# A change to a kernel

A Trainium2 kernel in raw Bass. Each change is traced through the code before it is run; then its result is given, and at the end why.

## The inputs

The reference program's inputs, by name, type and shape:

~~~text
x: float32 [8, 100, 256]
ctx_1024: float32 [8, 361, 256]
L0_attn_Win_f: float32 [1024, 256]
L0_attn_convw_f: float32 [512, 4]
L0_attn_convb_f: float32 [512]
L0_attn_Wx_f: float32 [80, 512]
L0_attn_Wdt_f: float32 [512, 16]
L0_attn_bdt_f: float32 [512]
L0_attn_Alog_f: float32 [512, 32]
L0_attn_Dp_f: float32 [512]
L0_attn_Wout_f: float32 [256, 512]
L0_attn_ln_g_f: float32 [256]
L0_attn_ln_b_f: float32 [256]
L0_attn_Win_b: float32 [1024, 256]
L0_attn_convw_b: float32 [512, 4]
L0_attn_convb_b: float32 [512]
L0_attn_Wx_b: float32 [80, 512]
L0_attn_Wdt_b: float32 [512, 16]
L0_attn_bdt_b: float32 [512]
L0_attn_Alog_b: float32 [512, 32]
L0_attn_Dp_b: float32 [512]
L0_attn_Wout_b: float32 [256, 512]
L0_attn_ln_g_b: float32 [256]
L0_attn_ln_b_b: float32 [256]
L0_attn_Wfuse: float32 [256, 512]
L0_attn_bfuse: float32 [256]
L0_xattn_Wv: float32 [256, 256]
L0_xattn_Wk: float32 [256, 256]
L0_xattn_Wq: float32 [256, 256]
L0_xattn_Wo: float32 [256, 256]
L0_xattn_bo: float32 [256]
L0_ffn_Wg: float32 [256, 8]
L0_ffn_W1: float32 [8, 256, 1024]
L0_ffn_b1: float32 [8, 1024]
L0_ffn_W2: float32 [8, 1024, 256]
L0_ffn_b2: float32 [8, 256]
L0_ffn_Ws1: float32 [256, 1024]
L0_ffn_bs1: float32 [1024]
L0_ffn_Ws2: float32 [1024, 256]
L0_ffn_bs2: float32 [256]
~~~

## The kernel

This version passes the check below. Parts that the changes do not touch are left out, as marked.

~~~python
from contextlib import ExitStack
import numpy as np
import concourse.bass as bass
from concourse import mybir
F32 = mybir.dt.float32
F32R = mybir.dt.float32r
BF16 = mybir.dt.bfloat16
I32 = mybir.dt.int32
U32 = mybir.dt.uint32
ALU = mybir.AluOpType
ACT = mybir.ActivationFunctionType
AX = mybir.AxisListType
P = 128
B, L, D = 8, 100, 256
T = B * L
KD = D // P
DI = 2 * D
CT = DI // P
N = 32
R = D // 16
TAPS = 4
S = 361
# ... lines 23 to 26 left out
HD = D // H
# ... lines 28 to 30 left out
E = 8
# ... lines 32 to 35 left out
Q = 2
BQ = B // Q
TQ = T // Q
DIRS = 2
PADS = 4
CP = 2
# ... lines 42 to 50 left out
SCALED_SLOTS, SB_DECAYS = 2, 2
INFLOW_BANK, DECAY_BANK, ROW_BANK, DTU_BANK = 2, 4, 6, 7
# ... lines 53 to 58 left out
TILES = (PICKS * T - E) // P + E
# ... lines 60 to 62 left out
RW = CW_AT + EA
W_SLOTS, X_SLOTS = 4, 5
LEVELS = (T - 1) // P + 1
# ... lines 66 to 69 left out
ROUTE_CONSTS = 13
KEY_BANK, HEAD_BANK = 7, 6
# ... lines 72 to 84 stand in the diff
def place(i):
    s, n = divmod(i, N)
    d, rest = divmod(s, Q * (CT // CP))
    q, cp = divmod(rest, CT // CP)
    return d, q, cp, n
# ... lines 90 to 97 left out
POOL_STEPS, DVE_STEPS, TURNED_STEPS = counts_of(on_pool), counts_of(on_dve), counts_of(turned_in)
BANK_STEPS = [i + 1 - TURNED_STEPS[i] for i in range(STEPS)]
# ... lines 100 to 119 stand in the diff
    for q in range(Q):
        for d in range(DIRS):
            for k in range(KD):
                jobs.append((("mixT", d, k, q), "v" if k else "a"))
    for h in range(B // 2):
        jobs.append((("fuse", h), "v"))
    for q in range(Q):
        for k in range(KD):
            jobs.append((("xn2T", k, q), "v" if q else "a"))
        for m in range(KD):
            jobs.append((("qT", m, q), "v"))
    for q in range(Q):
        for k in range(KD):
            jobs.append((("xn3T", k, q), "a"))
    return jobs
JOBS = bank_jobs()
JOB = {key: n for n, (key, _) in enumerate(JOBS)}
OWNER = [owner for _, owner in JOBS]
COPIED = [OWNER[:n + 1].count(OWNER[n]) for n in range(len(JOBS))]
def decoder_layer(nc, x, ctxT, winT, wxT, wdtT, woutT, vec, ln_g, ln_b, wfuseT, bfuse,
                  wqT, wkT, wvT, woT, bo, wg, w1, b1, w2, b2, out):
    stack = ExitStack()
    with stack:
        def sb(name, shape, dt=F32, scope=stack):
            return scope.enter_context(nc.sbuf_tensor(name, shape, dt))
        def sem(name):
# ... lines 146 to 152 stand in the diff
        prefer = sb("prefer", [L, E])
        x_tok = sb("x_tok", [L, B, D])
        xn_tok = sb("xn_tok", [L, B, D])
        stats = sb("stats", [L, DIRS * B, 6])
        moments = sb("moments", [L, DIRS * B, 2])
        var_eps = sb("var_eps", [L, DIRS * B])
        std = sb("std", [L, DIRS * B])
# ... lines 160 to 166 stand in the diff
        vec_sb = [sb(f"vec{d}", [P, CT, VEC], scope=mixing) for d in range(DIRS)]
        neg_a = [sb(f"neg_a{d}", [P, CT * N], scope=mixing) for d in range(DIRS)]
        wout_sb = [sb(f"wout{d}", [P, CT, D], scope=mixing) for d in range(DIRS)]
        wfuse_sb = sb("wfuse_sb", [P, DIRS * KD, D], scope=mixing)
        lng_sb = sb("lng_sb", [P, DIRS * KD], scope=mixing)
        lnb_sb = sb("lnb_sb", [P, DIRS * KD], scope=mixing)
        xT = sb("xT", [P, 4, T], scope=mixing)
        mixer = ExitStack()
        dt_sb = [sb(f"dt{d}", [P, CT, T], scope=mixer) for d in range(DIRS)]
        dtu = [sb(f"dtu{d}", [P, CT, T], scope=mixer) for d in range(DIRS)]
        u_sb = [sb(f"u{d}", [P, CT, T], scope=mixer) for d in range(DIRS)]
        gate = [sb(f"gate{d}", [P, CT, T], scope=mixer) for d in range(DIRS)]
        b_parts = [sb(f"b_parts{d}", [96, T], BF16, scope=mixer) for d in range(DIRS)]
        early = ExitStack()
        win_sb = [sb(f"win{d}", [P, KD, 2 * DI], scope=early) for d in range(DIRS)]
        u_pad = [sb(f"u_pad{r}", [P, B, L + TAPS - 1], scope=early) for r in range(PADS)]
# ... lines 183 to 188 stand in the diff
        c_row = [sb(f"c_row{r}", [P, TQ], scope=mixer) for r in range(C_SLOTS)]
        b_row = [sb(f"b_row{r}", [P, TQ], scope=mixer) for r in range(B_SLOTS)]
        sb_decay = [sb(f"sb_decay{r}", [P, W], scope=mixer) for r in range(SB_DECAYS)]
        dtu_tok = [xn_tok[:, r * BQ:(r + 1) * BQ, :] for r in range(2)]
        xT_flat = xT[:].rearrange("p k t -> p (k t)")
        slot_size = BQ * CP * P
        scaled = [xT_flat[0:L, r * slot_size:(r + 1) * slot_size].rearrange("l (b c) -> l b c", b=BQ)
                  for r in range(SCALED_SLOTS)]
        b_tok = xT_flat[0:L, SCALED_SLOTS * slot_size:SCALED_SLOTS * slot_size + DIRS * B * N]
# ... lines 198 to 200 left out
        rows_dram = [nc.dram_tensor(f"rows{d}", [2, N, T], F32, kind="Internal").ap() for d in range(DIRS)]
        mixer.close()
        late = ExitStack()
        mix_tok = [sb(f"mix_tok{d}", [L, B, D], scope=late) for d in range(DIRS)]
        attn = ExitStack()
        xn2T = sb("xn2T", [P, KD, T], scope=attn)
# ... lines 207 to 224 left out
        rows_src = sb("rows_src", [L, B, RW], scope=moe)
        xn3T = sb("xn3T", [P, KD, T], scope=moe)
# ... lines 227 to 229 left out
        before = sb("before", [L, L], scope=moe)
# ... lines 231 to 262 left out
        sums = nc.dram_tensor("sums", [T + P, D], F32, kind="Internal").ap()
        moe.close()
        consts = sem("consts")
        x_in = [sem(f"x_in{q}") for q in range(Q)]
# ... lines 267 to 272 stand in the diff
        shared_in = sem("shared_in")
        route_consts = sem("route_consts")
# ... lines 275 to 298 left out
        soft_ready = sem("soft_ready")
# ... lines 300 to 304 left out
        xn_ready = sem("xn_ready")
# ... lines 306 to 309 left out
        conv_ready = sem("conv_ready")
        u_ready = sem("u_ready")
        log_ready = sem("log_ready")
        dt_ready = sem("dt_ready")
        dtu_ready = sem("dtu_ready")
        log_a_ready = sem("log_a_ready")
        rate_ready = sem("rate_ready")
        neg_a_ready = sem("neg_a_ready")
        diag_ready = sem("diag_ready")
        parts_ready = sem("parts_ready")
        decay_zeroed = sem("decay_zeroed")
# ... lines 321 to 325 left out
        decay_ready = sem("decay_ready")
# ... lines 327 to 368 left out
        cw_ready = sem("cw_ready")
        hid_ready = sem("hid_ready")
# ... lines 371 to 377 stand in the diff
                eng.wait_ge(copied[OWNER[before]], COPIED[before])
        def job_result(eng, key):
            eng.wait_ge(job_done, JOB[key] + 1)
        def job_copied(eng, key):
            eng.wait_ge(copied[OWNER[JOB[key]]], COPIED[JOB[key]])
        def chunk(q):
            return slice(q * TQ, (q + 1) * TQ)
        def pair(h):
            return slice(2 * h, 2 * h + 2)
        def tile(k):
            return slice(k * P, (k + 1) * P)
# ... lines 389 to 399 left out
                eng.wait_ge(pv_done, step - 1)
        def hid_bank(k, ft):
# ... lines 402 to 407 stand in the diff
        @block.sync
        def _(sp):
# ... lines 410 to 415 stand in the diff
            for d in range(DIRS):
                sp.dma_start(wx_sb[d][:], wxT[d].rearrange("(c p) e -> p c e", p=P)).then_inc(mixw_in, 16)
                sp.dma_start(wdt_sb[d][:], wdtT[d]).then_inc(mixw_in, 16)
                sp.dma_start(wout_sb[d][:], woutT[d].rearrange("(c p) e -> p c e", p=P)).then_inc(mixw_in, 16)
# ... lines 420 to 427 stand in the diff
                job_copied(sp, ("x", d, Q - 1))
                sp.dma_start(rows_dram[d][1], c_rows[:]).then_inc(rows_stored, 16)
            def load_row(to, signal, which, i):
                d, q, _, n = place(i)
                sp.dma_start(to[:], rows_dram[d][which, n:n + 1, chunk(q)].rearrange("o t -> (o t)")
                             .partition_broadcast(P)).then_inc(signal, 16)
            def load_b_row(i):
                slot = i // POOL_EVERY % B_SLOTS
                load_row(b_row[slot], b_row_in[slot], 0, i)
# ... lines 437 to 442 stand in the diff
                    sp.wait_ge(product_ready, i - C_SLOTS + 1)
                load_row(c_row[i % C_SLOTS], c_row_in[i % C_SLOTS], 1, i)
# ... lines 445 to 454 left out
            def load_first(to, e, signal):
# ... lines 456 to 458 left out
                sp.dma_start(to[:, B1_AT:WP], b1[at].rearrange("e p f -> p (e f)")).then_inc(signal, 16)
# ... lines 460 to 468 left out
            sp.dma_start(rows_by_slot.rearrange("(k p) w -> p k w", p=P),
                         blank_rows[:].unsqueeze(1).broadcast_to([P, TILES, RW])).then_inc(blanks_stored, 16)
            sp.dma_start(sums[T:T + P], blank_rows[:, 0:D]).then_inc(blanks_stored, 16)
# ... lines 472 to 476 left out
            def load_weights(k):
                r, turn = k % W_SLOTS, k - W_SLOTS + 1
                e = sp.value_load(expert_of[0:1, k:k + 1], min_val=0, max_val=E - 1)
                if turn > 0:
                    sp.wait_ge(tile_silu, FT * turn)
                load_first(w_tile[r], e, w1_in[r])
                if turn > 0:
                    sp.wait_ge(tile_done, turn)
# ... lines 485 to 505 left out
            sp.dma_start(out.rearrange("b l d -> (b l) d"), sums[0:T]).then_inc(out_stored, 16)
            sp.wait_ge(out_stored, 16)
        @block.gpsimd
        def _(pool):
            made = 0
            def fill(t, value):
                nonlocal made
                nc.gpsimd.memset(t, value).then_inc(consts, 1)
                made += 1
                pool.wait_ge(consts, made)
            def where(t, compare, value, base, pattern, step):
                nonlocal made
                nc.gpsimd.affine_select(out=t, in_=t, compare_op=compare, fill=value, base=base, pattern=pattern,
                                        channel_multiplier=step).then_inc(consts, 1)
                made += 1
# ... lines 521 to 552 stand in the diff
                pool.wait_ge(b_row_in[turn % B_SLOTS], 16 * (turn // B_SLOTS + 1))
                if i >= RING:
                    pool.wait_ge(y_summed, i - RING + 1)
                nc.gpsimd.tensor_tensor(states[i % RING][:].rearrange("p (c t) -> p c t", c=CP),
                                        dtu[d][:, cp * CP:(cp + 1) * CP, chunk(q)],
                                        b_row[turn % B_SLOTS][:].unsqueeze(1).broadcast_to([P, CP, TQ]), ALU.mult
                                        ).then_inc(pool_inflow_ready, 1)
            def state_times_c(i):
                pool.wait_ge(c_row_in[i % C_SLOTS], 16 * (i // C_SLOTS + 1))
                pool.wait_ge(scan_done, i + 1)
                st = states[i % RING][:].rearrange("p (c t) -> p c t", c=CP)
                nc.gpsimd.tensor_tensor(st, st, c_row[i % C_SLOTS][:].unsqueeze(1).broadcast_to([P, CP, TQ]),
                                        ALU.mult).then_inc(product_ready, 1)
            pool.wait_ge(dtu_ready, DIRS * CT)
# ... lines 567 to 574 left out
            nc.gpsimd.tensor_tensor(st, st, c_row[last % C_SLOTS][:], ALU.mult).then_inc(product_ready, 1)
# ... lines 576 to 592 left out
            for r in range(2):
                for part in ctx_part[r]:
                    nc.gpsimd.memset(part[:, :, S:].bitcast(F32), 0.0).then_inc(kv_split, 1)
# ... lines 596 to 599 left out
            pool.wait_ge(xn_ready, (1 + DIRS + 1) * B)
# ... lines 601 to 641 left out
            for j in range(PICKS):
                for b in range(B):
                    at = bass.IndirectOffsetOnAxis(ap=slot_idx[:, j * B + b:j * B + b + 1], axis=0)
                    nc.gpsimd.indirect_dma_start(rows_by_slot, at, rows_src[:, b, :], None).then_inc(scattered, 16)
            pool.wait_ge(sums_set, 16 * (B // 2))
            for k in range(TILES):
# ... lines 648 to 651 left out
                nc.gpsimd.indirect_dma_start(sums, at, y_tile[k % 2][:], None, compute_op=ALU.add
                                             ).then_inc(tile_added, 16)
        @block.scalar
        def _(act):
            def root(norm, at):
                act.wait_ge(moments_ready, norm)
                nc.scalar.activation(std[:, at:at + BQ], var_eps[:, at:at + BQ], ACT.Sqrt).then_inc(std_ready, 1)
            def copy_out(key, dst, src, func=ACT.Copy, **how):
                job_result(act, key)
                nc.scalar.activation(dst, src, func, **how).then_inc(copied["a"], 1)
            for q in range(Q):
# ... lines 663 to 669 stand in the diff
                if d * CT + c >= PADS:
                    act.wait_ge(conv_ready, d * CT + c - PADS + 1)
                for q in range(Q):
                    key = ("u", d, c, q)
                    job_result(act, key)
                    nc.scalar.activation(u_sb[d][:, c, chunk(q)], bank(key)[:, 0:TQ], ACT.Identity,
                                         scale=vec_sb[d][:, c, V_TAP + TAPS - 1:V_TAP + TAPS],
                                         bias=vec_sb[d][:, c, V_CONVB:V_CONVB + 1]).then_inc(conv_opened, 1)
                    copy_out(key, u_pad[(d * CT + c) % PADS][:, q * BQ:(q + 1) * BQ, TAPS - 1:],
                             seqs(bank(key)[:, 0:TQ]))
            def silu_u(d, c):
                act.wait_ge(conv_ready, d * CT + c + 1)
                nc.scalar.activation(u_sb[d][:, c, :], u_sb[d][:, c, :], ACT.Silu).then_inc(u_ready, 1)
            def copy_x(d):
                if d:
                    act.wait_ge(parts_ready, d)
                    act.wait_ge(rows_stored, 16 * 2 * d)
                for q in range(Q):
                    key = ("x", d, q)
                    job_result(act, key)
                    nc.scalar.activation(rank_sb[:, chunk(q)], bank(key)[2 * N:2 * N + R, 0:TQ], ACT.Copy
                                         ).then_inc(rank_ready, 1)
                    nc.scalar.activation(b_rows[:, chunk(q)], bank(key)[0:N, 0:TQ], ACT.Copy).then_inc(rows_ready, 1)
# ... lines 693 to 699 stand in the diff
                job_copied(act, ("dt", d, c, Q - 1))
                nc.scalar.activation(e, v, ACT.Abs).then_inc(act_step, 1)
                act.wait_ge(act_step, steps + 1)
                nc.scalar.activation(e, e, ACT.Exp, scale=-1.0).then_inc(act_step, 1)
# ... lines 704 to 734 stand in the diff
                                     ACT.Copy).then_inc(dtu_tok_ready, 1)
            def scale_tokens(i):
                d, q, _, n = place(i)
                turn, s = TURNED_STEPS[i] - 1, i // N
                act.wait_ge(dtu_tok_ready, 2 * (s + 1))
                if turn >= SCALED_SLOTS:
                    act.wait_ge(inflow_turned, turn - SCALED_SLOTS + 1)
                for b in range(BQ):
                    at = (d * B + q * BQ + b) * N + n
                    ins = nc.scalar.activation(scaled[turn % SCALED_SLOTS][:, b, :], dtu_tok[s % 2][:, b, :],
                                               ACT.Identity, scale=b_tok[:, at:at + 1])
                ins.then_inc(scaled_ready, 1)
            def exponents(i, to, signal):
                d, q, cp, n = place(i)
                for j in range(CP):
                    c = cp * CP + j
                    nc.scalar.activation(
                        seqs(to[:, j * TQ:(j + 1) * TQ])[:, :, 1:],
                        seqs(dt_sb[d][:, c, chunk(q)])[:, :, 1:],
                        ACT.Exp, scale=neg_a[d][:, c * N + n:c * N + n + 1]).then_inc(signal, 1)
# ... lines 755 to 758 left out
            def sb_decays(i):
                turn = TURNED_STEPS[i] - 1
                if turn >= SB_DECAYS:
                    act.wait_ge(scan_done, i - TURN_EVERY * SB_DECAYS + 1)
                exponents(i, sb_decay[turn % SB_DECAYS], sb_decay_ready)
            act.wait_ge(b_tok_turned, 1)
            nc.scalar.activation(b_tok, ps[0:L, B_TOK_BANK, 0:DIRS * B * N], ACT.Copy).then_inc(b_tok_ready, 1)
            for h in range(2):
# ... lines 767 to 778 stand in the diff
                    bank_decays(i)
                if i + 3 < STEPS:
                    scale_tokens(i + 3)
                    sb_decays(i + 3)
                s, n = divmod(i, N)
                if s + 1 < SEG and n in COPY_DTU_AT:
                    copy_dtu(s + 1, COPY_DTU_AT.index(n))
            for d in range(DIRS):
                for h in range(B // 2):
                    copy_out(("mix", d, h), mix_tok[d][:, pair(h), :].rearrange("l b d -> l (b d)"),
                             bank(("mix", d, h))[0:L, :])
                    j = d * (B // 2) + h - 2
                    if j >= 0 and j % 2 == 0:
                        root(Q + 1 + j // 2, j // 2 * BQ)
# ... lines 793 to 799 stand in the diff
                    copy_mixed(d, 0, q)
            def high_queries(m, q):
                job_result(act, ("qT", m, q))
                for i in range(PAR):
                    ins = nc.scalar.activation(q_part[i][0][:, m, chunk(q)], bank(("qT", m, q))[:, 0:TQ],
                                               ACT.Identity, scale=par_mask[:, i:i + 1])
# ... lines 806 to 808 left out
            for k in range(KD):
                copy_out(("xn2T", k, 0), xn2T[:, k, chunk(0)], bank(("xn2T", k, 0))[:, 0:TQ])
            root(Q + DIRS * Q + 2, BQ)
# ... lines 812 to 853 left out
            for u in range(UNITS):
# ... lines 855 to 861 left out
                if u == ROWS_AT:
                    act.wait_ge(cwT_done, 1)
                    for q in range(Q):
                        nc.scalar.activation(cwT[:, chunk(q)], ps[0:EA, ROW_BANKS[q], 0:TQ], ACT.Copy
                                             ).then_inc(cwT_ready, 1)
            for q in range(Q):
                act.wait_ge(shared_done, q + 1)
                nc.scalar.activation(shared_sum[:, 1, chunk(q)], ps[:, 4 + 2 * q + 1, 0:TQ], ACT.Copy
                                     ).then_inc(shared_copied[1], 1)
            for k in range(TILES):
                if k >= 2:
                    act.wait_ge(tile_done, k - 1)
                for ft in range(FT):
                    if ft % 4 == 0:
                        act.wait_ge(tile_hid, 2 * k + ft // 4 + 1)
                    nc.scalar.activation(hid_tile[k % 2][:, ft, :],
                                         ps[:, hid_bank(k, ft), ft % 4 * P:(ft % 4 + 1) * P], ACT.Silu,
# ... lines 879 to 893 stand in the diff
                for n, (lhsT, rhs) in enumerate(pairs):
                    mm = nc.tensor.matmul(bank(key)[0:rows, 0:cols], lhsT, rhs, start=(n == 0),
                                          stop=(n == len(pairs) - 1))
                mm.then_inc(job_done, 1)
            def pair_product(key, pairs):
                job_bank_free(pe, key)
                for j in range(2):
                    b = 2 * key[-1] + j
                    for n, (lhsT, rhs) in enumerate(pairs):
                        mm = nc.tensor.matmul(bank(key)[0:L, j * D:(j + 1) * D], lhsT[:, b * L:(b + 1) * L], rhs,
                                              start=(n == 0), stop=(n == len(pairs) - 1))
                mm.then_inc(job_done, 1)
            def three(to, w, x, first, last):
# ... lines 907 to 931 stand in the diff
                for q in range(Q):
                    product(("x", d, q), 2 * N + R, TQ, [
                        (wx_sb[d][:, c, :], u_sb[d][:, c, chunk(q)]) for c in range(CT)])
                pe.wait_ge(rank_ready, Q * (d + 1))
# ... lines 936 to 942 stand in the diff
            pe.wait_ge(parts_ready, DIRS)
            pe.wait_ge(diag_ready, DIRS)
            def b_row_bank(i):
                d, q, _, n = place(i)
# ... lines 947 to 953 stand in the diff
                if s == 0:
                    pe.wait_ge(dtu_ready, CP)
                else:
                    pe.wait_ge(dtu_tok_ready, 2 * s + h)
                for j in range(2):
                    b = q * BQ + 2 * h + j
                    for k in range(CP):
                        mm = nc.tensor.transpose(ps[0:L, at, (j * CP + k) * P:(j * CP + k + 1) * P],
                                                 dtu[d][:, cp * CP + k, b * L:(b + 1) * L], ident[:])
                mm.then_inc(dtu_turned, 1)
            def turn_b():
# ... lines 965 to 971 stand in the diff
                turn = TURNED_STEPS[i] - 1
                pe.wait_ge(scaled_ready, turn + 1)
                if i >= TURN_EVERY:
                    pe.wait_ge(scan_done, i - TURN_EVERY + 1)
                for j in range(CP):
                    for b in range(BQ):
                        mm = nc.tensor.transpose(turned_inflow[:, j * TQ + b * L:j * TQ + (b + 1) * L],
                                                 scaled[turn % SCALED_SLOTS][:, b, tile(j)], ident[0:L, 0:L])
                mm.then_inc(inflow_turned, 1)
            def open_segment(s):
                d, q, cp, _ = place(s * N)
# ... lines 983 to 1002 left out
            for i in range(STEPS + SUM_LAG):
# ... lines 1004 to 1007 left out
                s, n = divmod(i, N)
# ... lines 1009 to 1011 left out
                if behind >= 0:
                    if behind % N == 0:
                        open_segment(behind // N)
                    sum_state(behind)
            pe.wait_ge(y_gated, SEG)
            for d in range(DIRS):
                for h in range(B // 2):
                    pair_product(("mix", d, h), [(u_sb[d][:, c, :], wout_sb[d][:, c, :]) for c in range(CT)])
            for q in range(Q):
# ... lines 1021 to 1027 stand in the diff
                        job_copied(pe, ("mixT", d, k, q))
                for h in range(q * BQ // 2, (q + 1) * BQ // 2):
                    pair_product(("fuse", h), [(xT[:, j, :], wfuse_sb[:, j, :]) for j in range(DIRS * KD)])
            pe.wait_ge(attnw_in, 16 * 4)
# ... lines 1032 to 1038 stand in the diff
                for m in range(KD):
                    product(("qT", m, q), P, TQ, [(wq_sb[:, k, tile(m)], xn2T[:, k, chunk(q)]) for k in range(KD)])
            def keys(b, r, m, at=KEY_BANK):
# ... lines 1042 to 1047 left out
                for k in range(KD):
                    mm = three(ps[:, at, 0:SE], [part[:, k, tile(m)] for part in wk_part],
                               [part[:, k, :] for part in ctx_part[r]], k == 0, k == KD - 1)
                mm.then_inc(k_done, 1)
            def values(b, r, part, at=KEY_BANK):
                if at == KEY_BANK:
                    if part == 0:
                        pe.wait_ge(k_copied, 2 * b + KD)
                    else:
                        pe.wait_ge(v_copied, 2 * b + part)
# ... lines 1058 to 1145 left out
            for k in range(KD):
                job_copied(pe, ("xn2T", k, 1))
            for part in range(2):
                values(0, 0, part, FIRST_VALUES[part])
            queries(1)
            pe.wait_ge(v_copied, 2)
            for m in range(KD):
                job_copied(pe, ("qT", m, 1))
# ... lines 1154 to 1157 left out
            spread_mass(B - 1)
            project_heads(B - 1)
# ... lines 1160 to 1166 stand in the diff
                pe.wait_ge(moew_in, MOEW)
                for b in range(B):
                    for k in range(KD):
                        mm = nc.tensor.matmul(ps[0:L, LOGITS_BANK, b * E:(b + 1) * E], xn3T[:, k, b * L:(b + 1) * L],
# ... lines 1171 to 1288 left out
        def _(dve):
# ... lines 1290 to 1300 left out
            def layer_norm(at, pairs):
# ... lines 1302 to 1314 left out
                for j, (src, dst) in enumerate(pairs):
                    nc.vector.tensor_scalar(dst, src, moments[:, at + j, 0:1], rstd[:, at + j:at + j + 1],
                                            ALU.subtract, ALU.mult).then_inc(xn_ready, 1)
            def norm_x(q, to=xn_tok):
                layer_norm(q * BQ, [(x_tok[:, b, :], to[:, b, 0:D]) for b in range(q * BQ, (q + 1) * BQ)])
            def copy_out(key, dst, src):
                job_result(dve, key)
                nc.vector.tensor_copy(dst, src).then_inc(copied["v"], 1)
            for r in range(PADS):
                nc.vector.memset(u_pad[r][:, :, 0:TAPS - 1], 0.0).then_inc(pad_zeroed, 1)
            for q in range(Q):
                dve.wait_ge(x_in[q], 16)
# ... lines 1327 to 1333 stand in the diff
                                    ).then_inc(mask_ready, 1)
            for d in range(DIRS):
                for c in range(CT):
                    ins = nc.vector.tensor_scalar(diag_d[d][:, c, :], ident[:], vec_sb[d][:, c, V_D:V_D + 1], None,
                                                  ALU.mult)
# ... lines 1339 to 1343 left out
            for d in range(DIRS):
                for c in range(CT):
                    g = d * CT + c
                    dve.wait_ge(conv_opened, Q * (g + 1))
                    for q in range(Q):
                        job_copied(dve, ("u", d, c, q))
                    padded, to = u_pad[g % PADS], seqs(u_sb[d][:, c, :])
                    for k in range(TAPS - 1):
                        tap = vec_sb[d][:, c, V_TAP + k:V_TAP + k + 1]
                        ins = nc.vector.scalar_tensor_tensor(to, padded[:, :, k:k + L], tap, to, ALU.mult, ALU.add)
                        if k < TAPS - 2:
                            step(ins)
                    ins.then_inc(conv_ready, 1)
            for d in range(DIRS):
                dve.wait_ge(rate_ready, d + 1)
# ... lines 1359 to 1369 stand in the diff
                step(nc.vector.tensor_tensor(rows, rows, part[0:N, :], ALU.subtract))
                step(nc.vector.tensor_copy(part_mid[:], rows))
                later(nc.vector.tensor_copy(part[N:2 * N, :], part_mid[:]))
                dve.wait_ge(dve_step, steps)
                nc.vector.tensor_tensor(part[2 * N:3 * N, :], rows, part_mid[:], ALU.subtract
                                        ).then_inc(parts_ready, 1)
            for d in range(DIRS):
                dve.wait_ge(rows_ready, Q * (d + 1))
                job_copied(dve, ("x", d, Q - 1))
                split_rows(b_rows, b_parts[d], 2 * (d + 1))
                for c in range(CT):
                    step_size(d, c)
            for key, _ in JOBS[JOB[("z", DIRS - 1, CT - 1, Q - 1)] - 7:][:8]:
                job_copied(dve, key)
            for slot in (decay, *(t[:] for t in sb_decay)):
                nc.vector.memset(seqs(slot)[:, :, 0:1], 0.0).then_inc(decay_zeroed, 1)
            dve.wait_ge(decay_zeroed, 1 + SB_DECAYS)
            def inflow(i):
                d, q, cp, _ = place(i)
                turn = DVE_STEPS[i] - 1
                dve.wait_ge(b_bank_ready, turn + 1)
# ... lines 1391 to 1396 left out
            def recur(i):
                st = states[i % RING][:]
                if turned_in(i):
                    turn = TURNED_STEPS[i]
                    dve.wait_ge(inflow_turned, turn)
                    dve.wait_ge(sb_decay_ready, CP * turn)
                    if i >= RING:
                        dve.wait_ge(y_summed, i - RING + 1)
                    rates, inflows = sb_decay[(turn - 1) % SB_DECAYS][:], turned_inflow
                else:
# ... lines 1407 to 1410 left out
                    dve.wait_ge(decay_ready, CP * BANK_STEPS[i])
                    rates, inflows = decay, st
                nc.vector.tensor_tensor_scan(st, rates, inflows, 0.0, ALU.mult, ALU.add).then_inc(scan_done, 1)
            def gated(s):
# ... lines 1415 to 1420 stand in the diff
            for i in range(STEPS):
                if i + 1 < STEPS and on_dve(i + 1):
                    inflow(i + 1)
                recur(i)
                s, n = divmod(i, N)
# ... lines 1426 to 1431 left out
            nc.vector.tensor_tensor(st, st, c_row[last % C_SLOTS][:], ALU.mult).then_inc(last_half, 1)
            gated(SEG - 1)
            for d in range(DIRS):
                for q in range(Q):
                    half = range(q * BQ, (q + 1) * BQ)
                    for h in half[::2]:
                        job_copied(dve, ("mix", d, h // 2))
                    layer_norm((d * Q + q) * BQ, [(mix_tok[d][:, b, :], mix_tok[d][:, b, :]) for b in half])
            for q in range(Q):
# ... lines 1441 to 1447 stand in the diff
                x_pair = x_tok[:, pair(h), :].rearrange("l b d -> l (b d)")
                nc.vector.tensor_tensor(x_pair, x_pair, bank(("fuse", h))[0:L, :], ALU.add
                                        ).then_inc(copied["v"], 1)
            dve.wait_ge(bias_added, 1)
            for q in range(Q):
                for h in range(q * BQ // 2, (q + 1) * BQ // 2):
                    add_fused(h)
                job_copied(dve, ("fuse", h))
# ... lines 1456 to 1470 left out
            def copy_values(b, r, part, at=KEY_BANK):
                dve.wait_ge(v_done, 2 * b + (part + 1))
                size, tiles = ((P, (0, 1)), (SL, (2,)))[part]
                for n, kt in enumerate(tiles):
                    to = v_sb[r][0:size, kt].rearrange("p h (c e) -> p h c e", e=HD)[:, :, 0:VW // HD:2, :]
# ... lines 1476 to 1507 left out
            def add_attention(b):
# ... lines 1509 to 1511 left out
                nc.vector.tensor_tensor(x2, x2, ps[0:L, KEY_BANK, 0:D], ALU.add).then_inc(x2_ready, 1)
# ... lines 1513 to 1568 left out
            def second_largest():
# ... lines 1570 to 1572 left out
                nc.vector.tensor_tensor(rt["both"][:], picks[:, 0], picks[:, 1], ALU.add).then_inc(both_ready, 1)
            def weights():
# ... lines 1575 to 1579 left out
                nc.vector.tensor_tensor(rows_src[:, :, CW_AT:CW_AT + E], rt["kept"][:], spread(tk["inv_den"][:], E),
                                        ALU.mult).then_inc(cw_ready, 1)
# ... lines 1582 to 1624 left out
            for q in range(Q):
                dve.wait_ge(shared_done, q + 1)
                nc.vector.tensor_copy(shared_sum[:, 0, chunk(q)], ps[:, 4 + 2 * q, 0:TQ]).then_inc(shared_copied[0], 1)
# ... lines 1628 to 1698 left out
~~~

## The check

Each version is built for the chip and then run in the instruction-level simulator with its race detector on. The run must end, and the outputs must be finite and agree with the reference within bounds. A version can fail by a data race, a semaphore race, a deadlock, NaN or inf, wrong values, a read of memory that it has not written, or a refusal by the build. The simulator fills memory that was never written with NaN and refuses most reads of bytes that still belong to an earlier tile. The race detector takes semaphore waits and drains, with what follows from them, as order. Queue order serves between TensorE's matmuls and transposes, except in the row-tile case below; on another engine it does not order a compute instruction's write after an earlier compute instruction's read, whatever the distance. It also counts as data races, when nothing orders them, two engines on one PSUM bank and 32-partition quadrant, reads included; two matmuls from different row tiles of one tiling mode into one bank and quadrant; and two Pool instructions in which different Q7 cores both read or both write the same 16 partitions, the cores being counted from each operand's start partition. A wait on an engine's compute instruction covers its earlier compute instructions. Most reads of SBUF or PSUM bytes last written under another tensor's name are refused, padding included.

## Change 1, to the kernel above

~~~diff
--- before.py
+++ after.py
@@ -72,13 +72,14 @@
 QUAD = 32
 PAR = QUAD // HD
 VW = 3 * HD
-HEAD_CONSTS = 7
+HEAD_CONSTS = 5
 MASS_AT, PROJECT_AT, KEYS_AT, VALUES_AT = 1, 2, (3, 4), (5, 6)
 QUADS = P // QUAD
 FIRST_KEYS, FIRST_VALUES = (0, 1), (4, 5)
-CONSTS = 12 + E
-TURNS = 4
-MIXW, MOEW = 16 * 11, 16 * 2
+CONSTS = 10 + E
+TURNS = 2
+MIXW, MOEW = 16 * 9, 16 * 2
+FIRST_BANK = 4
 W1_LOADED = 16 * 2
 V_TAP, V_CONVB, V_BDT, V_D, V_ALOG = 0, TAPS, TAPS + 1, TAPS + 2, TAPS + 3
 VEC = TAPS + 3 + N
@@ -100,20 +101,20 @@
 def bank_jobs():
     jobs = []
     for q in range(Q):
-        for d in range(DIRS):
-            for k in range(KD):
-                jobs.append((("xnT", d, k, q), "v" if d else "a"))
-    def channels(name, d, owner):
+        for k in range(KD):
+            jobs.append((("xnT", k, q), "a"))
+    def channel(name, d, c):
+        for q in range(Q):
+            jobs.append(((name, d, c, q), "a"))
+    for d in range(DIRS):
         for c in range(CT):
-            for q in range(Q):
-                jobs.append(((name, d, c, q), owner))
-    for d in range(DIRS):
-        channels("u", d, "a")
+            channel("u", d, c)
     for d in range(DIRS):
         for q in range(Q):
             jobs.append((("x", d, q), "a"))
-        channels("dt", d, "a")
-        channels("z", d, "a")
+        for c in range(CT):
+            channel("dt", d, c)
+            channel("z", d, c)
     for d in range(DIRS):
         for h in range(B // 2):
             jobs.append((("mix", d, h), "a"))
@@ -146,7 +147,6 @@
             return stack.enter_context(nc.semaphore(name))
         ps = stack.enter_context(nc.psum_tensor("ps", [P, 8, BANK], F32))
         ident = sb("ident", [P, P])
-        flip = sb("flip", [L, L])
         head_mask = sb("head_mask", [P, HT])
         par_mask = sb("par_mask", [P, PAR])
         one = sb("one", [P, 1])
@@ -160,7 +160,7 @@
         rstd = sb("rstd", [L, DIRS * B])
         bias_tok = sb("bias_tok", [L, 2, D])
         mixing = ExitStack()
-        row_sel = sb("row_sel", [96, N, P], BF16, scope=mixing)
+        row_sel = sb("row_sel", [96, N], BF16, scope=mixing)
         wx_sb = [sb(f"wx{d}", [P, CT, R + 2 * N], scope=mixing) for d in range(DIRS)]
         wdt_sb = [sb(f"wdt{d}", [R, DI], scope=mixing) for d in range(DIRS)]
         diag_d = [sb(f"diag_d{d}", [P, CT, P], scope=mixing) for d in range(DIRS)]
@@ -183,6 +183,7 @@
         part_mid = sb("part_mid", [N, T], BF16, scope=early)
         c_rows = sb("c_rows", [N, T], scope=early)
         early.close()
+        raw_step = [t[:].rearrange("p b t -> p (b t)")[:, 0:T] for t in u_pad]
         xn_flat = xn_tok[:].rearrange("p b d -> p (b d)")
         rank_sb, b_rows = xn_flat[0:R, 0:T], xn_flat[0:N, T:2 * T]
         states = [sb(f"states{r}", [P, W], scope=mixer) for r in range(RING)]
@@ -267,6 +268,9 @@
         win_in = [sem(f"win_in{d}") for d in range(DIRS)]
         vec_in = sem("vec_in")
         mixw_in = sem("mixw_in")
+        bias_in = sem("bias_in")
+        xT_reversed = sem("xT_reversed")
+        gate_ready = sem("gate_ready")
         attnw_in = sem("attnw_in")
         ctx_in = [sem(f"ctx_in{r}") for r in range(2)]
         moew_in = sem("moew_in")
@@ -371,7 +375,7 @@
         silu_done = sem("silu_done")
         out_ready = sem("out_ready")
         def bank(key):
-            return ps[:, JOB[key] % 8, :]
+            return ps[:, (JOB[key] + FIRST_BANK) % 8, :]
         def job_bank_free(eng, key):
             before = JOB[key] - 8
             if before >= 0:
@@ -402,6 +406,8 @@
             return k % 2 * 4 + ft // 4
         def seqs(ap):
             return ap.rearrange("p (b t) -> p b t", t=L)
+        def reverse(ap):
+            return seqs(ap)[:, :, ::-1]
         def spread(per_token, width):
             return per_token.broadcast_to([L, B, width])
         block = stack.enter_context(nc.Block())
@@ -410,6 +416,8 @@
             for q in range(Q):
                 half = slice(q * BQ, (q + 1) * BQ)
                 sp.dma_start(x_tok[:, half, :], x[half].rearrange("b l d -> l b d")).then_inc(x_in[q], 16)
+            for n, row in enumerate((bfuse, bo)):
+                sp.dma_start(bias_tok[:, n, :], row.partition_broadcast(L)).then_inc(bias_in, 16)
             for d in range(DIRS):
                 sp.dma_start(win_sb[d][:], winT[d].rearrange("(k p) e -> p k e", p=P)).then_inc(win_in[d], 16)
                 sp.dma_start(vec_sb[d][:], vec[d]).then_inc(vec_in, 16)
@@ -420,8 +428,6 @@
             sp.dma_start(wfuse_sb[:], wfuseT.rearrange("(k p) e -> p k e", p=P)).then_inc(mixw_in, 16)
             sp.dma_start(lng_sb[:], ln_g).then_inc(mixw_in, 16)
             sp.dma_start(lnb_sb[:], ln_b).then_inc(mixw_in, 16)
-            sp.dma_start(bias_tok[:, 0, :], bfuse.partition_broadcast(L)).then_inc(mixw_in, 16)
-            sp.dma_start(bias_tok[:, 1, :], bo.partition_broadcast(L)).then_inc(mixw_in, 16)
             for d in range(DIRS):
                 sp.wait_ge(rows_ready, Q * (d + 1))
                 sp.dma_start(rows_dram[d][0], b_rows).then_inc(rows_stored, 16)
@@ -437,6 +443,7 @@
             sp.wait_ge(parts_ready, DIRS)
             job_result(sp, ("z", DIRS - 1, CT - 1, Q - 1))
             sp.wait_ge(rows_stored, 16 * 2 * DIRS)
+            sp.wait_ge(soft_ready, DIRS * CT)
             load_b_row(POOL_AT)
             for i in range(STEPS):
                 if i >= C_SLOTS:
@@ -521,32 +528,20 @@
                 pool.wait_ge(consts, made)
             fill(ident[:], 0.0)
             where(ident[:], ALU.not_equal, 1.0, 0, [[-1, P]], 1)
-            fill(flip[:], 0.0)
-            where(flip[:], ALU.not_equal, 1.0, 1 - L, [[1, L]], 1)
             fill(head_mask[:], HD ** -0.5)
             where(head_mask[:], ALU.is_ge, 0.0, 0, [[-HD, HT]], 1)
             where(head_mask[:], ALU.is_ge, 0.0, HD - 1, [[HD, HT]], -1)
             fill(one[:], 1.0)
             for e in range(E):
                 fill(prefer[:, e:e + 1], float(E - e))
-            pool.wait_ge(mixw_in, MIXW)
-            pool.wait_ge(xn_ready, B)
             fill(row_sel[:], 0.0)
             for part in range(3):
-                where(row_sel[:], ALU.not_equal, 1.0, -part * N, [[-1, N], [0, P]], 1)
+                where(row_sel[:], ALU.not_equal, 1.0, -part * N, [[-1, N]], 1)
             assert made == CONSTS
+            pool.wait_ge(bias_in, 16 * 2)
+            pool.wait_ge(xn_ready, B)
             nc.gpsimd.tensor_tensor(x_tok[:], x_tok[:], bias_tok[:, 0:1, :].broadcast_to([L, B, D]), ALU.add
                                     ).then_inc(bias_added, 1)
-            for d in range(DIRS):
-                for c in range(CT):
-                    g = d * CT + c
-                    pool.wait_ge(soft_ready, g + 1)
-                    nc.gpsimd.tensor_tensor(dt_sb[d][:, c, :], dt_sb[d][:, c, :], dtu[d][:, c, :], ALU.add
-                                            ).then_inc(dt_ready, 1)
-                    pool.wait_ge(dt_ready, g + 1)
-                    pool.wait_ge(u_ready, g + 1)
-                    nc.gpsimd.tensor_tensor(dtu[d][:, c, :], dt_sb[d][:, c, :], u_sb[d][:, c, :], ALU.mult
-                                            ).then_inc(dtu_ready, 1)
             def pool_inflow(i):
                 d, q, cp, _ = place(i)
                 turn = i // POOL_EVERY
@@ -663,7 +658,7 @@
                 root(1 + q, q * BQ)
             for q in range(Q):
                 for k in range(KD):
-                    copy_out(("xnT", 0, k, q), xT[:, k, chunk(q)], bank(("xnT", 0, k, q))[:, 0:TQ])
+                    copy_out(("xnT", k, q), xT[:, k, chunk(q)], bank(("xnT", k, q))[:, 0:TQ])
             act.wait_ge(pad_zeroed, PADS)
             act.wait_ge(vec_in, 16 * DIRS)
             def copy_u(d, c):
@@ -693,7 +688,9 @@
                     copy_out(key, c_rows[:, chunk(q)], bank(key)[N:2 * N, 0:TQ])
             def softplus_parts(d, c):
                 nonlocal steps
-                v, e = gate[d][:, c, :], dtu[d][:, c, :]
+                v, e = raw_step[c], dtu[d][:, c, :]
+                if d:
+                    act.wait_ge(soft_ready, c + 1)
                 for q in range(Q):
                     copy_out(("dt", d, c, q), v[:, chunk(q)], bank(("dt", d, c, q))[:, 0:TQ], ACT.Identity,
                              bias=vec_sb[d][:, c, V_BDT:V_BDT + 1])
@@ -704,31 +701,29 @@
                 act.wait_ge(act_step, steps + 2)
                 steps += 2
                 nc.scalar.activation(dt_sb[d][:, c, :], e, ACT.Ln, bias=1.0).then_inc(log_ready, 1)
-            def gates(d):
+            def copy_gates(d, c):
+                for q in range(Q):
+                    copy_out(("z", d, c, q), gate[d][:, c, chunk(q)], bank(("z", d, c, q))[:, 0:TQ])
+            def silu_gates(d):
+                job_copied(act, ("z", d, CT - 1, Q - 1))
                 for c in range(CT):
-                    act.wait_ge(soft_ready, d * CT + c + 1)
-                    for q in range(Q):
-                        copy_out(("z", d, c, q), gate[d][:, c, chunk(q)], bank(("z", d, c, q))[:, 0:TQ], ACT.Silu)
+                    nc.scalar.activation(gate[d][:, c, :], gate[d][:, c, :], ACT.Silu).then_inc(gate_ready, 1)
             steps = 0
             for g in range(DIRS * CT):
                 copy_u(*divmod(g, CT))
-                if 1 <= g <= DIRS * CT - 2:
+                if g >= 1:
                     silu_u(*divmod(g - 1, CT))
+            silu_u(DIRS - 1, CT - 1)
             nc.scalar.preload_act_table_set("natural_log_exp_and_others")
-            copy_x(0)
             for d in range(DIRS):
                 act.wait_ge(log_a_ready, d + 1)
                 nc.scalar.activation(neg_a[d][:], neg_a[d][:], ACT.Exp).then_inc(rate_ready, 1)
-            for c in range(CT):
-                softplus_parts(0, c)
-            for c in (CT - 2, CT - 1):
-                silu_u(1, c)
-            gates(0)
-            nc.scalar.preload_act_table_set("natural_log_exp_and_others")
-            copy_x(1)
-            for c in range(CT):
-                softplus_parts(1, c)
-            gates(1)
+            act.wait_ge(conv_ready, DIRS * CT)
+            for d in range(DIRS):
+                copy_x(d)
+                for c in range(CT):
+                    softplus_parts(d, c)
+                    copy_gates(d, c)
             def copy_dtu(s, h, at=DTU_BANK):
                 act.wait_ge(dtu_turned, 2 * s + h + 1)
                 nc.scalar.activation(dtu_tok[s % 2][:, pair(h), :].rearrange("l b c -> l (b c)"), ps[0:L, at, :],
@@ -767,12 +762,14 @@
                 copy_dtu(0, h, FIRST_DTU_BANKS[h])
             act.wait_ge(b_tok_ready, 1)
             scale_tokens(0)
-            act.wait_ge(decay_zeroed, 1 + SB_DECAYS)
+            scale_tokens(2)
+            for d in range(DIRS):
+                silu_gates(d)
+            act.wait_ge(neg_a_ready, DIRS)
             act.wait_ge(dt_ready, DIRS * CT)
-            act.wait_ge(neg_a_ready, DIRS)
             sb_decays(0)
+            act.wait_ge(decay_zeroed, 1)
             bank_decays(1)
-            scale_tokens(2)
             sb_decays(2)
             for i in range(1, STEPS, 2):
                 if i > 1:
@@ -793,7 +790,8 @@
             root(Q + DIRS * Q, (DIRS * Q - 1) * BQ)
             def copy_mixed(d, k, q):
                 j, key = d * KD + k, ("mixT", d, k, q)
-                copy_out(key, xT[:, j, chunk(q)], bank(key)[:, 0:TQ], ACT.Identity,
+                turn = reverse if d else seqs
+                copy_out(key, seqs(xT[:, j, chunk(q)]), turn(bank(key)[:, 0:TQ]), ACT.Identity,
                          scale=lng_sb[:, j:j + 1], bias=lnb_sb[:, j:j + 1])
             for q in range(Q):
                 for d in range(DIRS):
@@ -879,15 +877,11 @@
                                          bias=w_tile[k % W_SLOTS][:, B1_AT + ft:B1_AT + ft + 1]).then_inc(tile_silu, 1)
         @block.tensor
         def _(pe):
-            def turned(key, src, how):
+            def turned(key, src):
                 job_bank_free(pe, key)
                 q = key[-1]
                 for b in range(BQ):
-                    to = bank(key)[:, b * L:(b + 1) * L]
-                    if how is order[0]:
-                        mm = nc.tensor.transpose(to, src(q * BQ + b), how)
-                    else:
-                        mm = nc.tensor.matmul(to, src(q * BQ + b), how, start=True, stop=True)
+                    mm = nc.tensor.transpose(bank(key)[:, b * L:(b + 1) * L], src(q * BQ + b), ident[0:L, 0:L])
                 mm.then_inc(job_done, 1)
             def product(key, rows, cols, pairs):
                 job_bank_free(pe, key)
@@ -907,25 +901,25 @@
                 for n, (i, j) in enumerate(((0, 0), (0, 1), (1, 0))):
                     mm = nc.tensor.matmul(to, w[i], x[j], start=(first and n == 0), stop=(last and n == 2))
                 return mm
-            order = (ident[0:L, 0:L], flip[:])
             pe.wait_ge(consts, TURNS)
             for q in range(Q):
                 pe.wait_ge(xn_ready, (q + 1) * BQ)
-                for d in range(DIRS):
-                    for k in range(KD):
-                        turned(("xnT", d, k, q), lambda b: xn_tok[:, b, tile(k)], order[d])
-            def in_product(name, half, d):
-                for c in range(CT):
-                    for q in range(Q):
-                        product((name, d, c, q), P, TQ, [
-                            (win_sb[d][:, k, half * DI + c * P:half * DI + (c + 1) * P],
-                             xT[:, d * KD + k, chunk(q)]) for k in range(KD)])
+                for k in range(KD):
+                    turned(("xnT", k, q), lambda b: xn_tok[:, b, tile(k)])
+            def in_product(name, half, d, c):
+                for q in range(Q):
+                    product((name, d, c, q), P, TQ, [
+                        (win_sb[d][:, k, half * DI + c * P:half * DI + (c + 1) * P],
+                         xT[:, d * KD + k, chunk(q)]) for k in range(KD)])
             for d in range(DIRS):
                 pe.wait_ge(win_in[d], 16)
-                for k in range(KD):
-                    for q in range(Q):
-                        job_copied(pe, ("xnT", d, k, q))
-                in_product("u", 0, d)
+                for q in range(Q):
+                    for k in range(KD):
+                        job_copied(pe, ("xnT", k, q))
+                if d:
+                    pe.wait_ge(xT_reversed, KD * Q)
+                for c in range(CT):
+                    in_product("u", 0, d, c)
             pe.wait_ge(mixw_in, MIXW)
             for d in range(DIRS):
                 pe.wait_ge(u_ready, (d + 1) * CT)
@@ -936,7 +930,7 @@
                 for c in range(CT):
                     for q in range(Q):
                         product(("dt", d, c, q), P, TQ, [(wdt_sb[d][:, tile(c)], rank_sb[:, chunk(q)])])
-                in_product("z", 1, d)
+                    in_product("z", 1, d, c)
             pe.wait_ge(consts, CONSTS)
             for key, _ in JOBS[JOB[("z", DIRS - 1, CT - 1, Q - 1)] - 7:][:8]:
                 job_copied(pe, key)
@@ -947,7 +941,7 @@
                 turn = DVE_STEPS[i] - 1
                 if turn >= 1:
                     pe.wait_ge(inflow_ready, turn)
-                nc.tensor.matmul(ps[:, ROW_BANK, 0:TQ], row_sel[:, n, :], b_parts[d][:, chunk(q)],
+                nc.tensor.matmul(ps[:, ROW_BANK, 0:TQ], row_sel[:, n:n + 1].broadcast_to([96, P]), b_parts[d][:, chunk(q)],
                                  start=True, stop=True).then_inc(b_bank_ready, 1)
             def turn_dtu(s, h, at=DTU_BANK):
                 d, q, cp, _ = place(s * N)
@@ -965,7 +959,7 @@
                 for d in range(DIRS):
                     for b in range(B):
                         mm = nc.tensor.matmul(ps[0:L, B_TOK_BANK, (d * B + b) * N:(d * B + b + 1) * N],
-                                              b_parts[d][:, b * L:(b + 1) * L], row_sel[:, :, 0], start=True,
+                                              b_parts[d][:, b * L:(b + 1) * L], row_sel[:], start=True,
                                               stop=True)
                 mm.then_inc(b_tok_turned, 1)
             def turn_inflow(i):
@@ -1021,7 +1015,7 @@
                 for d in range(DIRS):
                     pe.wait_ge(xn_ready, B + d * B + (q + 1) * BQ)
                     for k in range(KD):
-                        turned(("mixT", d, k, q), lambda b: mix_tok[d][:, b, tile(k)], order[d])
+                        turned(("mixT", d, k, q), lambda b: mix_tok[d][:, b, tile(k)])
             for q in range(Q):
                 for d in range(DIRS):
                     for k in range(KD):
@@ -1032,7 +1026,7 @@
             def turn_x2(q):
                 pe.wait_ge(xn_ready, (1 + DIRS) * B + (q + 1) * BQ)
                 for k in range(KD):
-                    turned(("xn2T", k, q), lambda b: xn_tok[:, b, tile(k)], order[0])
+                    turned(("xn2T", k, q), lambda b: xn_tok[:, b, tile(k)])
             def queries(q):
                 for k in range(KD):
                     job_copied(pe, ("xn2T", k, q))
@@ -1160,7 +1154,7 @@
             for q in range(Q):
                 pe.wait_ge(xn_ready, (1 + DIRS + 1) * B + (q + 1) * BQ)
                 for k in range(KD):
-                    turned(("xn3T", k, q), lambda b: rows_src[:, b, tile(k)], order[0])
+                    turned(("xn3T", k, q), lambda b: rows_src[:, b, tile(k)])
             def logits():
                 for k in range(KD):
                     job_copied(pe, ("xn3T", k, 1))
@@ -1327,7 +1321,9 @@
                 norm_x(q)
             for q in range(Q):
                 for k in range(KD):
-                    copy_out(("xnT", 1, k, q), xT[:, KD + k, chunk(q)], bank(("xnT", 1, k, q))[:, 0:TQ])
+                    job_copied(dve, ("xnT", k, q))
+                    nc.vector.tensor_copy(seqs(xT[:, KD + k, chunk(q)]), reverse(xT[:, k, chunk(q)])
+                                          ).then_inc(xT_reversed, 1)
             dve.wait_ge(vec_in, 16 * DIRS)
             dve.wait_ge(consts, HEAD_CONSTS)
             nc.vector.tensor_reduce(par_mask[:], head_mask[:].rearrange("p (j r) -> p r j", r=PAR), AX.X, ALU.add
@@ -1359,11 +1355,17 @@
                 nc.vector.tensor_scalar(neg_a[d][:], neg_a[d][:], -1.0, None, ALU.mult
                                         ).then_inc(neg_a_ready, 1)
             def step_size(d, c):
-                v, e, l = gate[d][:, c, :], dtu[d][:, c, :], dt_sb[d][:, c, :]
+                v, e, l = raw_step[c], dtu[d][:, c, :], dt_sb[d][:, c, :]
                 dve.wait_ge(log_ready, d * CT + c + 1)
                 step(nc.vector.scalar_tensor_tensor(l, v, 0.0, l, ALU.max, ALU.add))
                 step(nc.vector.tensor_scalar(v, e, 1.0, -1.0, ALU.add, ALU.add))
+                g = d * CT + c + 1
                 nc.vector.tensor_tensor(e, e, v, ALU.subtract).then_inc(soft_ready, 1)
+                dve.wait_ge(soft_ready, g)
+                nc.vector.tensor_tensor(l, l, e, ALU.add).then_inc(dt_ready, 1)
+                dve.wait_ge(dt_ready, g)
+                dve.wait_ge(u_ready, g)
+                nc.vector.tensor_tensor(e, l, u_sb[d][:, c, :], ALU.mult).then_inc(dtu_ready, 1)
             def split_rows(rows, part, stored):
                 step(nc.vector.tensor_copy(part[0:N, :], rows))
                 dve.wait_ge(rows_stored, 16 * stored)
@@ -1415,6 +1417,7 @@
                 d, q, cp, _ = place(s * N)
                 pair_of = slice(cp * CP, (cp + 1) * CP)
                 dve.wait_ge(y_summed, (s + 1) * N)
+                dve.wait_ge(gate_ready, d * CT + (cp + 1) * CP)
                 nc.vector.tensor_tensor(u_sb[d][:, pair_of, chunk(q)], ps[:, 0:CP, 0:TQ], gate[d][:, pair_of, chunk(q)],
                                         ALU.mult).then_inc(y_gated, 1)
             dve.wait_ge(dtu_ready, DIRS * CT)
@@ -1441,7 +1444,8 @@
                 for d in range(DIRS):
                     j, key = d * KD + 1, ("mixT", d, 1, q)
                     job_result(dve, key)
-                    nc.vector.tensor_scalar(xT[:, j, chunk(q)], bank(key)[:, 0:TQ], lng_sb[:, j:j + 1],
+                    turn = reverse if d else seqs
+                    nc.vector.tensor_scalar(seqs(xT[:, j, chunk(q)]), turn(bank(key)[:, 0:TQ]), lng_sb[:, j:j + 1],
                                             lnb_sb[:, j:j + 1], ALU.mult, ALU.add).then_inc(copied["v"], 1)
             def add_fused(h):
                 job_result(dve, ("fuse", h))
~~~

### Trace

1. The diff, in order.
- Constants: HEAD_CONSTS 5, CONSTS 18, TURNS 2, MIXW 144, FIRST_BANK 4.
- `bank_jobs`: four `xnT` jobs instead of eight, all owned by "a"; `dt` and `z` alternate per `c`.
- `flip` goes; `row_sel` becomes [96, N]; `raw_step` is a view of each `u_pad`.
- New semaphores `bias_in`, `xT_reversed`, `gate_ready`; `bank` gains an offset; `reverse` is added.
- SP: bias loads move forward; a `soft_ready` wait comes before the row loads.
- Pool: the `flip` fills and the dt/dtu products go; waits move.
- Activation: raw dt goes to `raw_step`; gates are copied, then SiLU runs in place later; `scale_tokens(2)` moves earlier; the `decay_zeroed` wait becomes 1; mixT copies reverse for d=1.
- PE: transposes only, a new product order, a broadcast stationary operand.
- DVE: reversed copies, the dt/dtu products, a gate wait, reversed mixT copies.

2. Counts. Pool makes ident 2, head_mask 3 (total 5), one (6), prefer 8 (14), row_sel 1+3 (18). This meets TURNS, HEAD_CONSTS and `assert made == CONSTS`. `mixw_in` gets 3 per direction plus wfuse, lng and lnb: 9 DMAs, 144. `bias_in` gets 32, and Pool waits for 32.

3. Do the banks and copy counts still agree? Four jobs vanish at the front and FIRST_BANK adds 4, so every job from ("u",0,0,0) (now n=4, bank 0) keeps its old bank modulo 8. `job_bank_free` looks 8 back, which is the same bank. Activation order: xnT by q,k; u by d,c,q; x; then dt(c,0), dt(c,1), z(c,0), z(c,1). PE issues `dt` then `in_product("z", 1, d, c)` inside the c loop. The two match the list from first job to last, so `copied["a"]` and `job_done` count correctly. "v" now starts at mixT; `xT_reversed` replaces its former xnT increments.

4. The reversal. DVE waits `job_copied(dve, ("xnT", k, q))`, then writes `xT[:, KD + k, chunk(q)]` from the reversed chunk, 4 increments. PE at d=1 waits `xT_reversed, KD * Q` = 4. Source and destination are different rows of xT, so overlap is no issue. Each sequence of 100 reverses on its own, as the flip product did. For mixT d=1 the transposed bank is read reversed into forward xT, once on Activation (k=0) and once on DVE (k=1). A step of -1 along the free dimension is an element step; the Trainium skill's VectorE page counts a step of ±1 as ordinary. Shapes on both sides are [128, 4, 100].

5. Can `raw_step` overwrite live `u_pad` data? Each view is 800 of 824 columns, four slots for c=0..3. Activation waits `conv_ready, DIRS * CT` = 8 before softplus, so the last tap read is done. For d=1 it waits `soft_ready, c + 1`, which DVE raises on `e - v` of (0,c), the last reader of that slot. At c=0 that is 1, at c=3 it is 4. All 800 columns are written by the two `copy_out` calls before Abs, which sits behind `job_copied(act, ("dt", d, c, Q - 1))`. The `act_step` waits order Exp and Ln; `log_ready` hands v, e and l to DVE.

6. Who overlays the early space? `states`, `c_row`, `b_row` and `sb_decay` share it with `u_pad`, `win_sb`, `part_mid` and `c_rows`.
- SP loads rows after parts_ready 2, the last z result, rows_stored 64 and soft_ready 8, which covers every old reader, the new `raw_step` reads included.
- Pool inflow waits dtu_ready 8 and `b_row_in`, whose DMA follows those SP waits.
- Activation reaches `sb_decays(0)` after copying the last z, so PE's `win_sb` reads are over, and after dt_ready 8. DVE had passed rows_stored 64 in `split_rows` before any d=1 dt_ready, so `c_rows` and `part_mid` are free too.
- DVE itself memsets after its last `step_size`, behind eight copied jobs.

7. Is `decay_zeroed >= 1` too little? The list is `decay`, sb_decay 0, sb_decay 1, on one in-order engine. The first increment is `decay`, the PSUM target of `bank_decays(1)`; the wait covers it. `sb_decays(0)` now precedes any such wait, but `exponents` writes `[:, :, 1:]` and the memset `[:, :, 0:1]`: no byte in common. The scan reads both parts after DVE's wait for 3 and `sb_decay_ready`. SBUF has no bank rule here.

8. The moved products in `step_size`. `e - v` raises soft_ready to g; DVE waits g; `l + e` raises dt_ready; DVE waits; u_ready g; then e is overwritten by `l * u`. Read-then-write on e is thus ordered. Both inputs start at partition 0, so the VectorE quadrant rule is not touched. Later waiters (PE `dtu_ready, CP`, Activation dt_ready 8, Pool dtu_ready 8) see unchanged totals.

9. Cycles? Activation finishes all u and eight SiLU steps, needing PE u products and DVE convolutions. It then needs log_a_ready, whose source is left out. copy_x(1) waits parts_ready 1 and rows_stored 32: DVE's split(0) needs rows_ready 2 and SP's two stores, which need the x(0) copies already made. softplus(1,0) waits soft_ready 1 from step_size(0,0), whose inputs came earlier. Nothing on DVE waits for a later Activation step. PE stalls only on banks Activation frees.

10. Gates. z is copied raw; `silu_gates(d)` waits for the copy of ("z", d, 3, 1), which covers the earlier ones, then writes in place. `gate_ready` reaches 4d+c+1; `gated(0)` needs 2, the last segment needs 8. That new wait orders the read. Activation issues this before the step loop, so DVE's wait is met. The removed preload is no loss of order: the skill's ScalarE page says the back end puts a load before each activation that needs one.

11. `scale_tokens(2)` moved up: turn 1 < SCALED_SLOTS, slot 1 of xT, after the last z result, so no product still reads xT. `dtu_tok_ready` 2 and b_tok_ready were already met or waited for. It uses no PSUM.

12. `row_sel`. `[[-1, N]]` with base -32·part places a 1 at p = 32·part + n, as before. The stationary [96, 128] operand has step 0, within the column-step range of the TensorE page; rows sum the three parts. In `turn_b`, [96, 32] gives [100, 32]. PE waits for CONSTS first. All `turned` callers pass F32 data with the F32 ident.

13. Bias and space. Pool adds to `x_tok` after bias_in 32 and xn_ready 8, past the statistics reads. `add_fused` waits `bias_added`. lng and lnb readers follow PE's MIXW wait. Allocation only shrinks; `row_sel` gives back about 8 KiB. How the left-out attention and expert tensors then overlay the mixing space cannot be seen.

14. Weighing. No printed line yields a fault. The riskiest access is raw dt in `u_pad` under memory later reused; `sp.wait_ge(soft_ready, DIRS * CT)` and `act.wait_ge(soft_ready, c + 1)` close it. Residual doubt lies in the shifted overlays and the builder's handling of a reversed view. The forecast is a pass.

Verdict before the run: it passes the check (chance of passing: 84 in 100).

### Result

The version passed the check. It also gave the right result on a Trainium2 chip.

## Why change 1 passed

A near version failed with a data race:

~~~text
PsumBankConflict: PSUM bank conflict (core 0): Activation WRITE(ps) and the earlier DVE WRITE(ps) both use PSUM bank 4, partitions 0-31, and nothing orders them: the earlier instruction is DVE instruction #124 and engine Activation is only synchronized with DVE instructions through #122.
Prior Instruction I-10801 : DVE Memset wait:S[copied_by_act]>=56 out=[dt.float32@ps_set+2048:[[4096, 128], [100, 8]]] mode=Const constant=0  update:S[decay_zeroed]++1
[cut]
~~~

From that version to this one:

~~~diff
--- before.py
+++ after.py
@@ -769,4 +769,5 @@
             act.wait_ge(dt_ready, DIRS * CT)
             sb_decays(0)
+            act.wait_ge(decay_zeroed, 1)
             bank_decays(1)
             sb_decays(2)
~~~

The place most easily broken is the first Activation write into the decay bank. DVE's memset loop over `(decay, *(t[:] for t in sb_decay))` writes column 0 of each sequence, and `exponents` writes `[:, :, 1:]`: the columns are disjoint, but `decay` lies in PSUM. The message's offset 2048, at 512 fp32 per bank, is bank 4, which is `DECAY_BANK`. By the check's rule, and by the Trainium skill's PSUM page, two engines collide on one bank and quadrant even at disjoint columns.

`act.wait_ge(decay_zeroed, 1)` stands directly before `bank_decays(1)`. `decay` is memset first, so the first increment is its completion. `sb_decays(0)` may precede the wait because `sb_decay` is SBUF and its bytes are disjoint.

The near version lacks only that line. Its latest DVE order on Activation was `dt_ready`. Instruction #122 is likely the last `l + e`, since one product, `l` times `u`, then separates it from memset #124. The message names that memset as the prior write. The Activation write is likely the first `bank_decays(1)` exponent; its id is cut. The old kernel waited for all three memsets.

The trace in hindsight. Step 7 decided it: it identifies `decay` as the PSUM target, places it first in the memset list and closes the access with the wait for 1. The near run confirms that closure.

Step 3 is false in "every job from ("u",0,0,0) (now n=4, bank 0) keeps its old bank modulo 8". That holds for u and x, but interleaving moves dt and z: ("z",0,0,0) was job 34, bank 2, and is now job 24, bank (24+4)%8 = 4; ("dt",0,1,0) goes from bank 4 to bank 6. The producer and owner order still agree, so nothing breaks.

Step 9's "PE stalls only on banks Activation frees" is too narrow: PE also waits for `xT_reversed`, `u_ready` and `rank_ready`, though none of these closes a cycle.

Step 9 left `log_a_ready` open, step 13 the overlays and step 14 the reversed view; the pass settles these for the build and simulator, and the chip run gave the right result.

To carry over. When a change weakens or moves a wait between a memset and another engine's writes, check whether the target is PSUM: disjoint columns of one bank and quadrant still need order, whereas the disjoint SBUF bytes of `sb_decay` here do not.
